# A change to a kernel

A Trainium2 kernel in raw Bass. Each change is traced through the code before it is run; then its result is given, and at the end why.

## The inputs

From the reference program:

~~~python
kernel_name = 'mk_xattn_seq_d1_seqx_r4_4a12cb'
~~~

The reference program's inputs, by name, type and shape:

~~~text
x: float32 [4, 512, 320]
ctx_2048: float32 [4, 512, 512]
fside_Bx4x4_0: float32 [4, 4, 4]
L0_xattn_w_q: float32 [320, 320]
L0_xattn_w_k: float32 [512, 320]
L0_xattn_w_v: float32 [512, 320]
L0_xattn_w_k_ip: float32 [512, 320]
L0_xattn_w_v_ip: float32 [512, 320]
L0_xattn_w_out: float32 [320, 320]
L0_xattn_b_out: float32 [320]
~~~

## The kernel

This version passes the check below. Parts that the changes do not touch are left out, as marked.

~~~python
import concourse.bass as bass
from concourse import mybir
from contextlib import ExitStack
def cross_attention_kernel(
    nc: bass.Bass,
    x: bass.AP,
    x_t: bass.AP,
    ctx_t: bass.AP,
    ctx_ip_t: bass.AP,
    bbox: bass.AP,
    w_q: bass.AP,
    w_k: bass.AP,
# ... lines 13 to 20 left out
):
# ... lines 22 to 26 left out
    B, S, D = x.shape
    C = ctx_t.shape[1]
    H, DH, NIP = 20, D // 20, 8
    T = ctx_t.shape[2] - NIP
    NEG = -10000.0
    GH = 4
    NG = H // GH
    NT = 4
    QT, KT = S // NT, T // NT
    HT = 128 // DH
    NC = C // 128
    TILES = [(t, min(128, D - 128 * t)) for t in range((D + 127) // 128)]
    ND = len(TILES)
    PAIRS = [(0, 0), (1, 0), (2, 0), (0, 1), (1, 1), (0, 2), (1, 2)]
    SR = DH * len(PAIRS)
    STEPS, SLOTS = NG * NT, GH
    UNITS = STEPS * SLOTS
# ... lines 44 to 58 stand in the diff
                + [("v", i) for i in range(NT)] + [("mt", 0)])
    EPILOGUE = [("pt", 0), ("pt", 1)] + [("oip", i) for i in range(ND)]
    PROJ = [("q", 0), ("k", 0), ("q", 1), ("k", 1), ("qk", 2)]
    NP = len(PROJ)
    def plan(has_last, has_next):
        def kept(task):
            if task[0] in NEXT or task in (("mt", 0), ("ips", 0)):
                return has_next
            return has_last or task[0] not in LAST
# ... lines 68 to 78 stand in the diff
        return b - 1 if task[0] in LAST else b
    class Turns:
        def __init__(self, tasks, half, odd):
            self.place = {task: n for n, task in enumerate(tasks)}
            self.half, self.odd, self.count = half, odd, len(tasks)
        def has(self, task):
            return task in self.place
        def bank(self, task):
            return (self.place[task] + self.odd) % 2
        def uses(self, task):
            return self.half + (self.place[task] + self.odd) // 2
        def done(self, task):
            return self.half * 2 + self.odd + self.place[task] + 1
    N0 = len(PROLOGUE)
    N1 = len(plan(False, True))
    NB = len(PLAN)
    assert NB % 2 == 0
    def turns(b, has_last, has_next):
        tasks = [plan(has_last, has_next)[at] for at in sorted(plan(has_last, has_next))]
        if not has_last:
            return Turns(tasks, N0 // 2, N0 % 2)
        return Turns(tasks, (N0 + N1) // 2 + (b - 1) * (NB // 2), (N0 + N1) % 2)
    PRO = Turns(PROLOGUE, 0, 0)
    before_end = N0 + N1 + (B - 2) * NB + len(plan(True, False))
    EPI = Turns(EPILOGUE, before_end // 2, before_end % 2)
    ctx = ExitStack()
    with ctx:
# ... lines 106 to 109 left out
        def sem(name):
            return ctx.enter_context(nc.semaphore(name))
        wq = sb("wq", [128, ND, D])
        wk = sb("wk", [128, NC, D])
        wv = sb("wv", [128, NC, D])
        wo = sb("wo", [128, ND, D])
# ... lines 116 to 119 left out
        xT = sb("xT", [128, ND, S])
        cT = sb("cT", [128, NC, T + NIP])
# ... lines 122 to 136 left out
        oT = sb("oT", [128, ND, S])
        xres = sb("xres", [128, NT, D])
        ob = sb("ob", [128, NT, D])
        tail_inv = sb("tail_inv", [128, S])
        tail_num = sb("tail_num", [128, S])
        cipT = sb("cipT", [128, NC, B * NIP])
# ... lines 143 to 148 left out
        ips = sb("ips", [128, NT, H * NIP])
# ... lines 150 to 165 left out
        pv_bank = [pb(f"pv_bank{i}") for i in range(2)]
        work = [pb(f"work{i}") for i in range(2)]
        tail_bank = mx_bank + st_bank
        x_in, c_in, xres_in = sem("x_in"), sem("c_in"), sem("xres_in")
        wq_in, wk_in, wv_in, wo_in = sem("wq_in"), sem("wk_in"), sem("wv_in"), sem("wo_in")
        wip_in, eye_in, box_in, cip_in, bias_in = (sem("wip_in"), sem("eye_in"), sem("box_in"),
                                                   sem("cip_in"), sem("bias_in"))
        zeroed_v, zeroed_p, idb_made = sem("zeroed_v"), sem("zeroed_p"), sem("idb_made")
        work_done = sem("work_done")
        work_free = [sem(f"work_free{i}") for i in range(2)]
        first_part = sem("first_part")
        parts_made = sem("parts_made")
        second_part = sem("second_part")
        parts_out = [sem(f"parts_out{i}") for i in range(NP)]
        stacked = [sem(f"stacked{t}") for t in range(ND)]
        values_made = sem("values_made")
        mx_done, mx_read = sem("mx_done"), sem("mx_read")
        m_step, m_parts = sem("m_step"), sem("m_parts")
        m_rows = sem("m_rows")
        st_done, exp_done, pv_done = sem("st_done"), sem("exp_done"), sem("pv_done")
        og_made, og_out = sem("og_made"), sem("og_out")
        placed = [sem(f"placed{t}") for t in range(ND)]
        den_in, den_inv, den_out, normed = sem("den_in"), sem("den_inv"), sem("den_out"), sem("normed")
        kip_first, kip_step, kip_parts, kip_out, kip_in = (sem("kip_first"), sem("kip_step"),
                                                           sem("kip_parts"), sem("kip_out"), sem("kip_in"))
        vip_out, vblocks_in, vb_made = sem("vip_out"), sem("vblocks_in"), sem("vb_made")
        box_step, mask_made = sem("box_step"), sem("mask_made")
        ip_masked, ip_max, ip_shifted, ip_exp, ip_step, ip_inv, ip_probs = (
            sem("ip_masked"), sem("ip_max"), sem("ip_shifted"), sem("ip_exp"), sem("ip_step"),
# ... lines 195 to 201 stand in the diff
        @block.sync
        def _(sp):
            def load_x(b):
                for t, rows in TILES:
                    sp.dma_start(xT[0:rows, t, :], x_t[b, 128 * t:128 * t + rows]).then_inc(x_in, 16)
            def load_ctx(b):
                sp.dma_start(cT[:, :, :], ctx_t[b].rearrange("(c p) n -> p c n", p=128)).then_inc(c_in, 16)
            def store_parts(i, b):
                sp.wait_ge(parts_made, NP * b + i + 1)
                if not (isinstance(b, int) and b == 0):
                    sp.wait_ge(stacked[i // 2], 16 * 2 * len(PAIRS) * b)
                sp.dma_start(parts_d[i].rearrange("i r s -> r i s"), parts[:, i]).then_inc(parts_out[i], 16)
            def fill_stack(kind, t, b, units_done, slots=range(len(PAIRS))):
                rows = TILES[t][1]
                tile, r = (2 * t + kind, 0) if rows == 128 else (NP - 1, kind * rows)
                stack, width = (qst, S) if kind == 0 else (kst, T)
                sp.wait_ge(parts_out[tile], 16 * (b + 1))
                if units_done is None:
# ... lines 220 to 231 left out
            def put_maxima(g, tn):
                which = ("mt", g)
                sp.wait_ge(work_free[tn.bank(which)], tn.uses(which) + 1)
                sp.dma_start(qst[SR:SR + 3, g * GH:(g + 1) * GH, :].rearrange("i h s -> i (h s)"),
                             mT[:, :]).then_inc(m_rows, 16)
            def place_output(b, g, tn=None):
                n = NG * b + g
                sp.wait_ge(og_made, n + 1)
                read = ("oip", g // 2)
                if g % 2 == 0 and tn is not None and tn.has(read):
                    sp.wait_ge(work_free[tn.bank(read)], tn.uses(read) + 1)
                sp.dma_start(og_d[g].rearrange("j c d s -> (j c d) s"), og[:, g % 2]).then_inc(og_out, 16)
                sp.wait_ge(og_out, 16 * (n + 1))
                t, r = g // 2, (g % 2) * GH * DH
                sp.dma_start(denc[:, g % 2, :], og_d[g, :, 1, 0].rearrange("j (r w) -> j r w", r=128 // GH)).then_inc(den_in, 16)
                sp.dma_start(num[r:r + GH * DH, t, :], og_d[g, :, 0]).then_inc(placed[t], 16)
            def spread_den(b, g):
# ... lines 249 to 251 left out
                sp.dma_start(den_d[g].rearrange("j (r w) -> j r w", r=128 // GH), denc[:, g % 2, :]).then_inc(den_out, 16)
                sp.wait_ge(den_out, 16 * (n + 1))
                sp.dma_start(den[r:r + GH * DH, t, :],
                             den_d[g].unsqueeze(1).broadcast_to([GH, DH, S])).then_inc(placed[t], 16)
            def load_residual(b):
                sp.dma_start(xres[:, :, :], x[b].rearrange("(n p) d -> p n d", p=QT)).then_inc(xres_in, 16)
            def store_output(b, i, tn):
                sp.wait_ge(work_free[tn.bank(("f", i))], tn.uses(("f", i)) + 1)
                sp.dma_start(out[b, i * QT:(i + 1) * QT], ob[:, i]).then_inc(stored, 16)
            def stack_ip_keys():
                sp.wait_ge(kip_parts, 1)
                for t, rows in TILES:
                    sp.dma_start(kip_d[:, 128 * t:128 * t + rows].rearrange("i r m -> r i m"),
                                 kipp[0:rows, :, t]).then_inc(kip_out, 16)
                sp.wait_ge(kip_out, 16 * ND)
                for slot, pair in enumerate(PAIRS):
                    sp.dma_start(kipst[slot * DH:(slot + 1) * DH, :, :],
                                 kip_d[pair[1]].rearrange("(h d) m -> d h m", d=DH)).then_inc(kip_in, 16)
            def store_ip_values(tn):
                sp.wait_ge(work_free[tn.bank(("vip", 0))], tn.uses(("vip", 0)) + 1)
                sp.dma_start(vip_d, vips[:, :]).then_inc(vip_out, 16)
            def lay_blocks():
                sp.wait_ge(vip_out, 16)
                sp.wait_ge(zeroed_p, 3)
                for h in range(H):
                    t, r = h // HT, h % (2 * HT) * NIP
                    sp.dma_start(vblocks[r:r + NIP, :, t, h % HT * DH:(h % HT + 1) * DH],
                                 vip_d.rearrange("(b k) c -> k b c", k=NIP)[:, :, h * DH:(h + 1) * DH]).then_inc(vblocks_in, 16)
            def iteration(b, has_last, has_next):
                tn = turns(b, has_last, has_next)
                for s in range(STEPS):
                    if s % 4 == 2 and tn.has(("mt", (s + 2) // 4 % NG)):
                        put_maxima((s + 2) // 4 % NG, tn)
                    if s == 0 and has_last:
                        place_output(b - 1, NG - 1)
                    if s == 1 and has_last:
                        fill_stacks(2, b, UNITS * b)
                    if s == 2 and has_last:
                        spread_den(b - 1, NG - 1)
                    if s > 4 and s % 4 == 0:
                        spread_den(b, s // 4 - 2)
                    if s == 3 and not has_last:
# ... lines 294 to 301 stand in the diff
                    if s == 17 and has_last:
                        for i in range(NT - 1 if has_next else NT):
                            store_output(b - 1, i, tn)
                        if not has_next:
                            load_residual(b)
                    if s == 8 and has_next:
                        fill_stacks(0, b + 1, UNITS * b + 32)
                        for i in range(2, NP):
                            store_parts(i, b + 1)
# ... lines 311 to 316 stand in the diff
                            sp.wait_ge(work_done, tn.done(("v", NT - 1)))
                            load_ctx(b + 2)
                    if s == STEPS - 1:
                        spread_den(b, NG - 2)
                if has_last and has_next:
                    store_output(b - 1, NT - 1, tn)
                if has_next:
                    load_residual(b)
            sp.dma_start(wq[:, 0:2, :], w_q[0:256].rearrange("(t p) d -> p t d", p=128)).then_inc(wq_in, 16)
            sp.dma_start(wq[0:TILES[-1][1], ND - 1, :], w_q[256:D]).then_inc(wq_in, 16)
            load_x(0)
            load_ctx(0)
            sp.dma_start(cipT[:, :, :], ctx_ip_t.rearrange("(c p) m -> p c m", p=128)).then_inc(cip_in, 16)
# ... lines 330 to 338 left out
            put_maxima(0, PRO)
# ... lines 340 to 344 left out
            for t, rows in TILES:
                sp.dma_start(wo[0:rows, t, :], w_out[128 * t:128 * t + rows]).then_inc(wo_in, 16)
            sp.dma_start(bias[:, :], b_out.unsqueeze(0).broadcast_to([128, D])).then_inc(bias_in, 16)
# ... lines 348 to 351 left out
            for i in range(NT):
                sp.wait_ge(tail_ob, i + 1)
                sp.dma_start(out[B - 1, i * QT:(i + 1) * QT], ob[:, i]).then_inc(stored, 16)
            sp.wait_ge(stored, 16 * NT * B)
            for t in range(ND):
                sp.wait_ge(stacked[t], 16 * 2 * len(PAIRS) * B)
        @block.tensor
# ... lines 359 to 395 stand in the diff
                elif kind in ("ips", "ips_first"):
                    if kind == "ips_first":
                        pe.wait_ge(kip_in, 16 * len(PAIRS))
                    for n in range(NT):
                        for j in range(GH):
                            h = i * GH + j
                            last = nc.tensor.matmul(bank[:, (n * GH + j) * NIP:(n * GH + j + 1) * NIP],
                                                    qst[0:SR, h, n * QT:(n + 1) * QT],
                                                    kipst[:, h, NIP * b:NIP * b + NIP],
                                                    start=True, stop=True)
                elif kind == "pt":
                    pe.wait_ge(ip_probs, b + 1)
                    cols = min(128, H * NIP - 128 * i)
                    for n in range(NT):
                        last = nc.tensor.transpose(bank[0:cols, n * QT:(n + 1) * QT],
                                                   ipp[:, n, 128 * i:128 * i + cols], idf[:, :])
                elif kind == "oip":
                    if i == 0:
                        taken(("pt", 0), tn)
                        taken(("pt", 1), tn)
                        pe.wait_ge(vb_made, b + 1)
# ... lines 417 to 443 stand in the diff
                i = UNITS * b + s * SLOTS + j
                if kt == 0 and j == 0:
                    pe.wait_ge(m_rows, 16 * (NG * b + g + 1))
                if not (isinstance(i, int) and i < 2):
                    pe.wait_ge(exp_done, i - 1)
                nc.tensor.matmul(st_bank[j % 2][0:KT, :], kst[:, h, kt * KT:(kt + 1) * KT], qst[:, h, :],
                                 start=True, stop=True).then_inc(st_done, 1)
            def mx(b, u, j):
                g, n = u // NT, u % NT
                h = g * GH + j
                i = UNITS * b + u * SLOTS + j
                if n == 0 and j == 0 and g % 2 == 0:
                    pe.wait_ge(stacked[g // 2], 16 * 2 * len(PAIRS) * (b + 1))
                if not (isinstance(i, int) and i < 2):
                    pe.wait_ge(mx_read, i - 1)
                nc.tensor.matmul(mx_bank[j % 2][:, 0:T], qst[0:SR, h, n * QT:(n + 1) * QT], kst[0:SR, h, :],
                                 start=True, stop=True).then_inc(mx_done, 1)
            def pv(b, s):
                g, kt = s // NT, s % NT
                if kt == 0:
                    pe.wait_ge(values_made, NG * b + g + 1)
                    earlier = NG * b + g - {0: 1, 1: 3}.get(g, 2)
                    if not (isinstance(earlier, int) and earlier < 0):
                        pe.wait_ge(og_made, earlier + 1)
                pe.wait_ge(exp_done, UNITS * b + (s + 1) * SLOTS)
                for j in range(GH):
                    last = nc.tensor.matmul(pv_bank[g % 2][32 * j:32 * (j + 1), :], vaug[:, kt, g * GH + j, :],
                                            P[:, s % 2, j, :], start=(kt == 0), stop=(kt == NT - 1))
# ... lines 472 to 478 stand in the diff
                        u = s + LEAD
                        if u < STEPS:
# ... lines 481 to 489 stand in the diff
            pe.wait_ge(zeroed_v, 4)
            pe.wait_ge(wq_in, 32)
            for which in PROLOGUE:
                if which == ("k", 0):
                    pe.wait_ge(wk_in, 16)
                if which == ("v", 0):
# ... lines 496 to 502 stand in the diff
            iteration(0, False, True)
            for b in range(1, B - 1):
                iteration(b, True, True)
            iteration(B - 1, True, False)
            for which in EPILOGUE[:2]:
                task(which, B - 1, EPI)
            pe.wait_ge(og_made, NG * B)
            pe.wait_ge(pick_made, 1)
            for c in (1, 0):
                nc.tensor.matmul(pv_bank[c][0:GH * DH, :], pick[:, c, :], og[:, (NG - 1) % 2, :],
                                 start=True, stop=True).then_inc(picked, 1)
            for which in EPILOGUE[2:]:
                task(which, B - 1, EPI)
            pe.wait_ge(mx_read, UNITS * B)
            pe.wait_ge(exp_done, UNITS * B)
            for t in range(ND):
                if t < ND - 1:
                    taken(("oip", t), EPI)
                for i in range(NT):
                    if t == ND - 1:
                        pe.wait_ge(tail_made, i + 1)
                    last = nc.tensor.matmul(tail_bank[i][:, 0:D], oT[:, t, i * QT:(i + 1) * QT], wo[:, t, :],
                                            start=(t == 0), stop=(t == ND - 1))
                    if t == ND - 1:
                        last.then_inc(tail_f, 1)
        @block.scalar
        def _(act):
            def copy_out(dst, src, which, tn):
                nc.scalar.activation(dst, src, ACT.Copy).then_inc(work_free[tn.bank(which)], 1)
            def task(which, b, tn):
                kind, i = which
                if kind in ("oip", "f"):
                    return
                bank = work[tn.bank(which)]
                act.wait_ge(work_done, tn.done(which))
                if which in PROJ:
                    n = PROJ.index(which)
                    if not (isinstance(b, int) and b == 0):
                        act.wait_ge(parts_out[n], 16 * b)
                    nc.scalar.activation(parts[:, n, 0, :], bank[:, :], ACT.Copy).then_inc(first_part, 1)
                elif kind == "v":
                    if i == 0 and not (isinstance(b, int) and b == 0):
                        act.wait_ge(values_made, NG * b)
                    copy_out(vst[:, i, :], bank[0:KT, 0:D], which, tn)
                elif kind == "mt":
                    n = NG * b + i
                    if not (isinstance(n, int) and n == 0):
                        act.wait_ge(m_rows, 16 * n)
                    copy_out(mT[:, :], bank[:, :].bitcast(bf16)[0:3 * GH * NT, 0:128], which, tn)
                elif kind in ("ips", "ips_first"):
                    if not (isinstance(b, int) and b == 0):
                        act.wait_ge(ip_masked, b)
                    nc.scalar.activation(ips[:, :, i * GH * NIP:(i + 1) * GH * NIP],
                                         bank[:, 0:NT * GH * NIP].rearrange("p (n c) -> p n c", n=NT),
                                         ACT.Copy, scale=SCALE).then_inc(work_free[tn.bank(which)], 1)
                elif kind == "pt":
                    cols = min(128, H * NIP - 128 * i)
                    copy_out(pT[0:cols, i, :], bank[0:cols, :], which, tn)
                elif kind == "kip":
                    for t, rows in TILES:
                        nc.scalar.activation(kipp[0:rows, 0, t], bank[0:rows, t * B * NIP:(t + 1) * B * NIP],
                                             ACT.Copy).then_inc(kip_first, 1)
                elif kind == "vip":
                    copy_out(vips[:, :], bank[0:B * NIP, 0:D], which, tn)
            def exp(b, s, j):
                i = UNITS * b + s * SLOTS + j
                act.wait_ge(st_done, i + 1)
                step = STEPS * b + s
                if j == 0 and not (isinstance(step, int) and step < 2):
                    act.wait_ge(pv_done, step - 1)
                nc.scalar.activation(P[:, s % 2, j, :], st_bank[j % 2][0:KT, :], ACT.Exp,
                                     scale=SCALE).then_inc(exp_done, 1)
            def take_output(b, g):
                n = NG * b + g
                act.wait_ge(pv_done, NT * (n + 1))
                earlier = n - {0: 1, 1: 3}.get(g, 2)
                if not (isinstance(earlier, int) and earlier < 0):
                    act.wait_ge(og_out, 16 * (earlier + 1))
# ... lines 581 to 592 stand in the diff
                        if (s, j) == (17, 0):
                            act.wait_ge(ip_shifted, b + 1)
                            nc.scalar.activation(ipp[:, :, :], ipp[:, :, :], ACT.Exp).then_inc(ip_exp, 1)
                take_output(b, NG - 1)
            act.dma_start(wk[:, :, :], w_k.rearrange("(c p) d -> p c d", p=128)).then_inc(wk_in, 16)
            act.dma_start(boxes[:, :, :, :].rearrange("p b m c -> p (b m c)"),
                          bbox.rearrange("b m c -> (b m c)").unsqueeze(0).broadcast_to([128, B * 16])).then_inc(box_in, 16)
            act.dma_start(gxy[:, :, :], grid.rearrange("(n p) c -> p n c", p=QT)).then_inc(box_in, 16)
            act.wait_ge(c_in, 16)
            act.dma_start(wip[:, :, :], w_k_ip.rearrange("(c p) d -> p c d", p=128)).then_inc(wip_in, 16)
            act.dma_start(wv[:, :, :], w_v.rearrange("(c p) d -> p c d", p=128)).then_inc(wv_in, 16)
            for which in PROLOGUE:
                task(which, 0, PRO)
                if which == ("v", 0):
                    act.dma_start(wip[:, :, :], w_v_ip.rearrange("(c p) d -> p c d", p=128)).then_inc(wip_in, 16)
# ... lines 608 to 611 left out
            for which in EPILOGUE:
                task(which, B - 1, EPI)
        @block.vector
        def _(dve):
            def task(which, b, tn):
                kind, i = which
                if kind not in ("q", "k", "qk", "oip", "f", "kip"):
                    return
                bank = work[tn.bank(which)]
                free = work_free[tn.bank(which)]
                if which in PROJ:
                    p = PROJ.index(which)
                    n = NP * b + p
                    dve.wait_ge(first_part, n + 1)
                    if not (isinstance(n, int) and n < 2):
                        dve.wait_ge(parts_made, n if p == 0 else n - 1)
                    nc.vector.tensor_tensor(resid[:, p % 2, :], bank[:, :], parts[:, p, 0, :],
                                            ALU.subtract).then_inc(free, 1)
                    dve.wait_ge(free, tn.uses(which) + 1)
                    nc.vector.tensor_copy(parts[:, p, 1, :], resid[:, p % 2, :]).then_inc(second_part, 1)
                elif kind == "oip":
                    rows = TILES[i][1]
                    dve.wait_ge(work_done, tn.done(which))
                    dve.wait_ge(normed, ND * b + i + 1)
                    nc.vector.tensor_tensor(oT[0:rows, i, :], bank[0:rows, :], num[0:rows, i, :],
                                            ALU.add).then_inc(free, 1)
                elif kind == "f":
                    dve.wait_ge(work_done, tn.done(which))
                    if i == 0:
                        dve.wait_ge(res_made, b + 1)
                        if not (isinstance(b, int) and b == 0):
                            dve.wait_ge(stored, 16 * NT * b)
                    nc.vector.tensor_tensor(ob[:, i, :], bank[:, 0:D], xres[:, i, :], ALU.add).then_inc(free, 1)
                elif kind == "kip":
                    w = B * NIP
                    dve.wait_ge(kip_first, ND)
                    for t, rows in TILES:
                        nc.vector.tensor_tensor(kipr[0:rows, t], bank[0:rows, t * w:(t + 1) * w],
                                                kipp[0:rows, 0, t], ALU.subtract).then_inc(kip_step, 1)
                    dve.wait_ge(kip_step, ND)
                    for t, rows in TILES:
                        nc.vector.tensor_copy(kipp[0:rows, 1, t], kipr[0:rows, t]).then_inc(kip_step, 1)
                    dve.wait_ge(kip_step, 2 * ND)
                    for t, rows in TILES:
                        last = nc.vector.tensor_tensor(kipp[0:rows, 2, t], kipr[0:rows, t], kipp[0:rows, 1, t], ALU.subtract)
                        if t < ND - 1:
                            last.then_inc(kip_step, 1)
                    last.then_inc(kip_parts, 1)
                    dve.wait_ge(kip_parts, 1)
                    nc.vector.memset(kipr[0:1, 0, 0:1], 0.0).then_inc(free, 1)
            def row_max(b, u, j):
                n = u % NT
                i = UNITS * b + u * SLOTS + j
# ... lines 665 to 667 left out
            def cut_maxima(b, g):
                n = NG * b + g
                w = GH * NT
                dve.wait_ge(mx_read, UNITS * b + (g + 1) * NT * SLOTS)
                nc.vector.tensor_scalar(mparts[:, 0:w], mrow[:, :], -1.0, None, ALU.mult).then_inc(m_step, 1)
                dve.wait_ge(m_step, 3 * n + 1)
                nc.vector.scalar_tensor_tensor(out=mres[:, :], in0=mrow[:, :], scalar=-1.0, in1=mparts[:, 0:w],
                                               op0=ALU.mult, op1=ALU.subtract).then_inc(m_step, 1)
                dve.wait_ge(m_step, 3 * n + 2)
                nc.vector.tensor_copy(mparts[:, w:2 * w], mres[:, :]).then_inc(m_step, 1)
                dve.wait_ge(m_step, 3 * n + 3)
                nc.vector.tensor_tensor(mparts[:, 2 * w:3 * w], mres[:, :], mparts[:, w:2 * w],
                                        ALU.subtract).then_inc(m_parts, 1)
            def invert_den(b, g):
                dve.wait_ge(den_in, 16 * (NG * b + g + 1))
# ... lines 683 to 689 stand in the diff
                        if u < STEPS:
                            row_max(b, u, j)
                        elif has_next:
                            row_max(b + 1, u - STEPS, j)
                        if j == SLOTS - 1 and s % NT == 1:
                            if u < STEPS:
# ... lines 696 to 703 stand in the diff
                        if s > 4 and (s % NT, j) == (3, 2):
                            invert_den(b, s // NT - 1)
                        if (s, j) == (16, 0):
                            dve.wait_ge(ip_masked, b + 1)
                            nc.vector.tensor_reduce(ipmax[:, :], ipp[:, :, :].rearrange("p n (h k) -> p (n h) k", k=NIP),
                                                    axis=AX.X, op=ALU.max).then_inc(ip_max, 1)
                        if (s, j) == (18, 0):
                            dve.wait_ge(ip_exp, b + 1)
                            nc.vector.tensor_reduce(ipden[:, :], ipp[:, :, :].rearrange("p n (h k) -> p (n h) k", k=NIP),
                                                    axis=AX.X, op=ALU.add).then_inc(ip_step, 1)
                            dve.wait_ge(ip_step, b + 1)
                            nc.vector.reciprocal(ipden[:, :], ipden[:, :]).then_inc(ip_inv, 1)
            for padded in (xT, wq, wo, oT):
                nc.vector.memset(padded[TILES[-1][1]:128, ND - 1, :], 0.0).then_inc(zeroed_v, 1)
# ... lines 718 to 725 left out
            nc.vector.tensor_tensor(cmp[:, 0], cmp[:, 0], cmp[:, 1], ALU.mult).then_inc(box_step, 1)
            nc.vector.tensor_tensor(cmp[:, 2], cmp[:, 2], cmp[:, 3], ALU.mult).then_inc(box_step, 1)
            dve.wait_ge(box_step, 4 * B + 2)
            nc.vector.tensor_tensor(cmp[:, 0], cmp[:, 0], cmp[:, 2], ALU.mult).then_inc(box_step, 1)
# ... lines 730 to 733 left out
            nc.vector.tensor_scalar(mask_rows[:, :, 4:8], inside, 1.0, -NEG, ALU.subtract, ALU.mult).then_inc(mask_made, 1)
            dve.wait_ge(box_step, 4 * B + 4)
            nc.vector.tensor_scalar(mask_rows[:, :, 0:4], anyin[:, :].unsqueeze(2).broadcast_to([128, B * NT, 4]),
                                    NEG, None, ALU.mult).then_inc(mask_made, 1)
            for which in PROLOGUE:
# ... lines 739 to 741 left out
                if which[0] == "v":
                    for j in range(SLOTS):
                        row_max(0, which[1], j)
                if which == ("mt", 0):
                    cut_maxima(0, 0)
                task(which, 0, PRO)
            for u in range(NT, LEAD):
                for j in range(SLOTS):
                    row_max(0, u, j)
            iteration(0, False, True)
# ... lines 752 to 764 stand in the diff
                dve.wait_ge(tail_f, i + 1)
# ... lines 766 to 782 stand in the diff
                n = NP * b + p
                pool.wait_ge(second_part, n + 1)
                if not (isinstance(b, int) and b == 0):
                    pool.wait_ge(parts_out[p], 16 * b)
                nc.gpsimd.tensor_tensor(out=parts[:, p, 2, :], in0=resid[:, p % 2, :], in1=parts[:, p, 1, :],
                                        op=ALU.subtract).then_inc(parts_made, 1)
            def lay_values(b, g, tn):
                if g == 0:
                    for i in (NT - 2, NT - 1):
                        pool.wait_ge(work_free[tn.bank(("v", i))], tn.uses(("v", i)) + 1)
                if not (isinstance(b, int) and b == 0):
                    pool.wait_ge(pv_done, STEPS * (b - 1) + NT * (g + 1))
                nc.gpsimd.tensor_copy(
                    vaug[:, :, g * GH:(g + 1) * GH, 0:DH],
                    vst[:, :, g * GH * DH:(g + 1) * GH * DH].rearrange("p n (h d) -> p n h d", d=DH)).then_inc(values_made, 1)
            def normalise(b, t):
                rows = TILES[t][1]
                pool.wait_ge(placed[t], (b + 1) * (64 if t < 2 else 32))
                nc.gpsimd.tensor_tensor(out=num[0:rows, t], in0=num[0:rows, t], in1=den[0:rows, t],
                                        op=ALU.mult).then_inc(normed, 1)
            def add_bias(b):
                pool.wait_ge(xres_in, 16 * (b + 1))
                nc.gpsimd.tensor_tensor(out=xres[:, :, :], in0=xres[:, :, :],
                                        in1=bias[:, :].unsqueeze(1).broadcast_to([128, NT, D]),
                                        op=ALU.add).then_inc(res_made, 1)
            heads = ipp[:, :, :].rearrange("p n (h k) -> p (n h) k", k=NIP)
            def mask_scores(b, tn):
                pool.wait_ge(work_free[tn.bank(("ips", 4))], tn.uses(("ips", 4)) + 1)
                if tn.has(("pt", 1)):
                    pool.wait_ge(work_done, tn.done(("pt", 1)))
                for n in range(NT):
                    last = nc.gpsimd.tensor_tensor(
# ... lines 815 to 817 left out
                last.then_inc(ip_masked, 1)
# ... lines 819 to 822 left out
            def probabilities(b):
                pool.wait_ge(ip_inv, b + 1)
                nc.gpsimd.tensor_tensor(out=heads, in0=heads, in1=ipden[:, :].unsqueeze(2).broadcast_to([128, NT * H, NIP]),
                                        op=ALU.mult).then_inc(ip_probs, 1)
            def lay_ip_values(b, tn):
                if isinstance(b, int) and b == 0:
                    pool.wait_ge(vblocks_in, 16 * H)
                if tn.has(("oip", 2)):
                    pool.wait_ge(work_done, tn.done(("oip", 2)))
# ... lines 832 to 890 left out
        args.append(nc.dram_tensor(name, a.shape, _mybir.dt.from_np(a.dtype), kind="ExternalInput").ap())
# ... lines 892 to 914 left out
~~~

## The check

Each version is built for the chip and then run in the instruction-level simulator with its race detector on. The run must end, and the outputs must be finite and agree with the reference within bounds. A version can fail by a data race, a semaphore race, a deadlock, NaN or inf, wrong values, a read of memory that it has not written, or a refusal by the build. The simulator fills memory that was never written with NaN and refuses most reads of bytes that still belong to an earlier tile.

## Change 1, to the kernel above

~~~diff
--- before.py
+++ after.py
@@ -44,15 +44,14 @@
     LEAD = 6
     SCALE = float(DH) ** -0.5
     PLAN = {
-        (0, 3): ("q", 0), (1, 1): ("pt", 0), (1, 3): ("k", 0), (2, 2): ("mt", 1), (2, 3): ("ips", 1),
-        (3, 1): ("q", 1), (4, 1): ("pt", 1), (4, 3): ("k", 1), (5, 1): ("oip", 0), (6, 2): ("mt", 2),
-        (6, 3): ("ips", 2), (7, 1): ("qk", 2), (7, 3): ("oip", 1), (8, 2): ("oip", 2),
-        (9, 1): ("v", 0), (10, 2): ("mt", 3), (10, 1): ("f", 0), (10, 3): ("ips", 3),
-        (11, 1): ("v", 1), (12, 2): ("f", 1), (13, 1): ("v", 2), (14, 2): ("mt", 4),
-        (14, 3): ("ips", 4), (15, 1): ("v", 3), (16, 1): ("f", 2), (18, 2): ("mt", 0),
-        (18, 3): ("ips", 0), (19, 3): ("f", 3),
+        1: ("q", 0), 4: ("k", 0), 8: ("pt", 0), 10: ("mt", 1), 11: ("ips", 1), 12: ("pt", 1),
+        13: ("q", 1), 16: ("k", 1), 21: ("oip", 0), 22: ("qk", 2), 26: ("mt", 2), 27: ("ips", 2),
+        29: ("oip", 1), 34: ("oip", 2), 36: ("f", 0), 39: ("f", 1), 42: ("mt", 3), 43: ("ips", 3),
+        44: ("v", 0), 48: ("v", 1), 52: ("v", 2), 58: ("mt", 4), 59: ("ips", 4), 60: ("v", 3),
+        65: ("f", 2), 69: ("f", 3), 74: ("mt", 0), 75: ("ips", 0),
     }
-    FIRST = {(3, 3): ("vip", 0), (5, 1): ("ips_first", 0)}
+    FIRST = {21: ("ips_first", 0), 36: ("vip", 0)}
+    PIECES = {"q": ND, "k": NC, "qk": NC, "v": NC, "f": ND, "vip": NC}
     NEXT = ("q", "k", "qk", "v")
     LAST = ("pt", "oip", "f")
     PROLOGUE = ([("q", 0), ("k", 0), ("q", 1), ("k", 1), ("qk", 2), ("kip", 0)]
@@ -68,11 +67,16 @@
         kept_tasks = {at: task for at, task in PLAN.items() if kept(task)}
         if not has_last:
             kept_tasks.update(FIRST)
-            kept_tasks[5, 3] = kept_tasks.pop((2, 3))
+            kept_tasks[29] = kept_tasks.pop(11)
         if not has_next:
-            for early, late in (((11, 1), (12, 2)), ((13, 1), (16, 1)), ((15, 1), (19, 3))):
-                kept_tasks[early] = kept_tasks.pop(late)
+            kept_tasks[44] = kept_tasks.pop(65)
+            kept_tasks[48] = kept_tasks.pop(69)
         return kept_tasks
+    def by_piece(has_last, has_next):
+        return {at + c: (task, c) for at, task in plan(has_last, has_next).items()
+                for c in range(PIECES.get(task[0], 1))}
+    def by_end(has_last, has_next):
+        return {at + PIECES.get(task[0], 1) - 1: task for at, task in plan(has_last, has_next).items()}
     def batch_of(task, b):
         if task[0] in NEXT or task in (("mt", 0), ("ips", 0)):
             return b + 1
@@ -195,7 +199,8 @@
             sem("ip_inv"), sem("ip_probs"))
         res_made, stored = sem("res_made"), sem("stored")
         pick_made = sem("pick_made")
-        picked, tail_step, tail_made, tail_f, tail_ob = (sem("picked"), sem("tail_step"), sem("tail_made"),
+        picked, tail_inverted, tail_normed, tail_made, tail_f, tail_ob = (
+            sem("picked"), sem("tail_inverted"), sem("tail_normed"), sem("tail_made"),
                                                          sem("tail_f"), sem("tail_ob"))
         wip = sb("wip", [128, NC, D])
         block = ctx.enter_context(nc.Block())
@@ -294,8 +299,8 @@
                         store_ip_values(tn)
                     if s == 5 and not has_last:
                         lay_blocks()
-                    if s % 4 == 1 and s > 4:
-                        place_output(b, s // 4 - 1, tn)
+                    if s == 17:
+                        place_output(b, 3, tn)
                     if s == 4 and has_next:
                         store_parts(0, b + 1)
                         store_parts(1, b + 1)
@@ -311,6 +316,8 @@
                     if s == 8 and has_next and not (isinstance(b, int) and b == B - 2):
                         sp.wait_ge(work_done, tn.done(("qk", 2)))
                         load_x(b + 2)
+                    if s in (6, 10, 14):
+                        place_output(b, s // 4 - 1, tn)
                     if s == 16 and has_next:
                         fill_stacks(1, b + 1, UNITS * b + 64)
                         if not (isinstance(b, int) and b == B - 2):
@@ -359,37 +366,32 @@
         def _(pe):
             def taken(task, tn):
                 pe.wait_ge(work_free[tn.bank(task)], tn.uses(task) + 1)
-            def task(which, b, tn):
+            def piece(which, c, b, tn):
                 kind, i = which
                 bank = work[tn.bank(which)]
                 uses = tn.uses(which)
-                if not (isinstance(uses, int) and uses == 0):
+                ends = c == PIECES.get(kind, 1) - 1
+                if c == 0 and not (isinstance(uses, int) and uses == 0):
                     pe.wait_ge(work_free[tn.bank(which)], uses)
                 if kind == "q":
-                    if i == 0:
+                    if i == 0 and c == 0:
                         pe.wait_ge(x_in, 16 * ND * (b + 1))
-                    for c in range(ND):
-                        last = nc.tensor.matmul(bank[:, :], wq[:, c, 128 * i:128 * (i + 1)],
-                                                xT[:, c, :], start=(c == 0), stop=(c == ND - 1))
+                    last = nc.tensor.matmul(bank[:, :], wq[:, c, 128 * i:128 * (i + 1)],
+                                            xT[:, c, :], start=(c == 0), stop=ends)
                 elif kind == "k":
-                    if i == 0:
+                    if i == 0 and c == 0:
                         pe.wait_ge(c_in, 16 * (b + 1))
-                    for c in range(NC):
-                        last = nc.tensor.matmul(bank[:, :], wk[:, c, 128 * i:128 * (i + 1)],
-                                                cT[:, c, :], start=(c == 0), stop=(c == NC - 1))
+                    last = nc.tensor.matmul(bank[:, :], wk[:, c, 128 * i:128 * (i + 1)],
+                                            cT[:, c, :], start=(c == 0), stop=ends)
                 elif kind == "qk":
-                    for c in range(NC):
-                        if c < ND:
-                            nc.tensor.matmul(bank[0:64, :], wq[:, c, 128 * i:D], xT[:, c, :],
-                                             start=(c == 0), stop=(c == ND - 1))
-                        last = nc.tensor.matmul(bank[64:128, :], wk[:, c, 128 * i:D], cT[:, c, :],
-                                                start=(c == 0), stop=(c == NC - 1))
+                    if c < ND:
+                        nc.tensor.matmul(bank[0:64, :], wq[:, c, 128 * i:D], xT[:, c, :],
+                                         start=(c == 0), stop=(c == ND - 1))
+                    last = nc.tensor.matmul(bank[64:128, :], wk[:, c, 128 * i:D], cT[:, c, :],
+                                            start=(c == 0), stop=ends)
                 elif kind == "v":
-                    for c in range(NC):
-                        if tn is PRO:
-                            mx(0, i, c)
-                        last = nc.tensor.matmul(bank[0:KT, 0:D], cT[:, c, i * KT:(i + 1) * KT], wv[:, c, :],
-                                                start=(c == 0), stop=(c == NC - 1))
+                    last = nc.tensor.matmul(bank[0:KT, 0:D], cT[:, c, i * KT:(i + 1) * KT], wv[:, c, :],
+                                            start=(c == 0), stop=ends)
                 elif kind == "mt":
                     pe.wait_ge(m_parts, NG * b + i + 1)
                     last = nc.tensor.transpose(bank[:, :].bitcast(bf16)[0:3 * GH * NT, 0:128], mparts[:, :], idb[:, :])
@@ -417,27 +419,30 @@
                     last = nc.tensor.matmul(bank[0:TILES[i][1], :], vb[:, i, 0:TILES[i][1]], pT[:, i // 2, :],
                                             start=True, stop=True)
                 elif kind == "f":
-                    if i == 0:
+                    if i == 0 and c == 0:
                         pe.wait_ge(wo_in, 16 * ND)
                         for t in range(ND):
                             taken(("oip", t), tn)
-                    for t in range(ND):
-                        last = nc.tensor.matmul(bank[:, 0:D], oT[:, t, i * QT:(i + 1) * QT], wo[:, t, :],
-                                                start=(t == 0), stop=(t == ND - 1))
+                    last = nc.tensor.matmul(bank[:, 0:D], oT[:, c, i * QT:(i + 1) * QT], wo[:, c, :],
+                                            start=(c == 0), stop=ends)
                 elif kind == "kip":
                     pe.wait_ge(cip_in, 16)
                     pe.wait_ge(wip_in, 16)
                     for t, rows in TILES:
-                        for c in range(NC):
+                        for cc in range(NC):
                             last = nc.tensor.matmul(bank[0:rows, t * B * NIP:(t + 1) * B * NIP],
-                                                    wip[:, c, 128 * t:128 * t + rows], cipT[:, c, :],
-                                                    start=(c == 0), stop=(c == NC - 1))
+                                                    wip[:, cc, 128 * t:128 * t + rows], cipT[:, cc, :],
+                                                    start=(cc == 0), stop=(cc == NC - 1))
                 elif kind == "vip":
-                    pe.wait_ge(wip_in, 32)
-                    for c in range(NC):
-                        last = nc.tensor.matmul(bank[0:B * NIP, 0:D], cipT[:, c, :], wip[:, c, :],
-                                                start=(c == 0), stop=(c == NC - 1))
-                last.then_inc(work_done, 1)
+                    if c == 0:
+                        pe.wait_ge(wip_in, 32)
+                    last = nc.tensor.matmul(bank[0:B * NIP, 0:D], cipT[:, c, :], wip[:, c, :],
+                                            start=(c == 0), stop=ends)
+                if ends:
+                    last.then_inc(work_done, 1)
+            def task(which, b, tn):
+                for c in range(PIECES.get(which[0], 1)):
+                    piece(which, c, b, tn)
             def st(b, s, j):
                 g, kt = s // NT, s % NT
                 h = g * GH + j
@@ -472,7 +477,7 @@
                 last.then_inc(pv_done, 1)
             def iteration(b, has_last, has_next):
                 tn = turns(b, has_last, has_next)
-                tasks = plan(has_last, has_next)
+                pieces = by_piece(has_last, has_next)
                 for s in range(STEPS):
                     for j in range(SLOTS):
                         st(b, s, j)
@@ -481,9 +486,9 @@
                             mx(b, u, j)
                         elif has_next:
                             mx(b + 1, u - STEPS, j)
-                        if (s, j) in tasks:
-                            which = tasks[s, j]
-                            task(which, batch_of(which, b), tn)
+                        if s * SLOTS + j in pieces:
+                            which, c = pieces[s * SLOTS + j]
+                            piece(which, c, batch_of(which, b), tn)
                         if j == 1 and s > 0:
                             pv(b, s - 1)
                 pv(b, STEPS - 1)
@@ -496,7 +501,10 @@
                     pe.wait_ge(wv_in, 16)
                 if which == ("mt", 0):
                     pe.wait_ge(idb_made, 1)
-                task(which, 0, PRO)
+                for c in range(PIECES.get(which[0], 1)):
+                    if which[0] == "v":
+                        mx(0, which[1], c)
+                    piece(which, c, 0, PRO)
             for u in range(NT, LEAD):
                 for j in range(SLOTS):
                     mx(0, u, j)
@@ -581,12 +589,12 @@
                 nc.scalar.activation(og[:, g % 2, :], pv_bank[g % 2][:, :], ACT.Copy).then_inc(og_made, 1)
             def iteration(b, has_last, has_next):
                 tn = turns(b, has_last, has_next)
-                tasks = plan(has_last, has_next)
+                tasks = by_end(has_last, has_next)
                 for s in range(STEPS):
                     for j in range(SLOTS):
                         exp(b, s, j)
-                        if (s, j) in tasks:
-                            which = tasks[s, j]
+                        if s * SLOTS + j in tasks:
+                            which = tasks[s * SLOTS + j]
                             task(which, batch_of(which, b), tn)
                         if j == 2 and s > 0 and s % NT == 0:
                             take_output(b, s // NT - 1)
@@ -683,7 +691,7 @@
                 nc.vector.reciprocal(denc[:, g % 2, :], denc[:, g % 2, :]).then_inc(den_inv, 1)
             def iteration(b, has_last, has_next):
                 tn = turns(b, has_last, has_next)
-                tasks = plan(has_last, has_next)
+                tasks = by_end(has_last, has_next)
                 for s in range(STEPS):
                     for j in range(SLOTS):
                         u = s + LEAD
@@ -696,8 +704,8 @@
                                 cut_maxima(b, u // NT)
                             elif has_next:
                                 cut_maxima(b + 1, u // NT - NG)
-                        if (s, j) in tasks:
-                            which = tasks[s, j]
+                        if s * SLOTS + j in tasks:
+                            which = tasks[s * SLOTS + j]
                             task(which, batch_of(which, b), tn)
                         if (s, j) == (2, 2) and has_last:
                             invert_den(b - 1, NG - 1)
@@ -752,13 +760,15 @@
             for b in range(1, B - 1):
                 iteration(b, True, True)
             iteration(B - 1, True, False)
+            def tail_invert(i):
+                q = slice(i * QT, (i + 1) * QT)
+                nc.vector.reciprocal(tail_inv[0:rows, q], pv_bank[1][0:rows, q]).then_inc(tail_inverted, 1)
             def tail_heads(i):
-                q, rows = slice(i * QT, (i + 1) * QT), GH * DH
-                nc.vector.reciprocal(tail_inv[0:rows, q], pv_bank[1][0:rows, q]).then_inc(tail_step, 1)
-                dve.wait_ge(tail_step, 2 * i + 1)
+                q = slice(i * QT, (i + 1) * QT)
+                dve.wait_ge(tail_inverted, i + 1)
                 nc.vector.tensor_tensor(tail_num[0:rows, q], pv_bank[0][0:rows, q], tail_inv[0:rows, q],
-                                        ALU.mult).then_inc(tail_step, 1)
-                dve.wait_ge(tail_step, 2 * i + 2)
+                                        ALU.mult).then_inc(tail_normed, 1)
+                dve.wait_ge(tail_normed, i + 1)
                 nc.vector.tensor_tensor(oT[0:rows, ND - 1, q], work[EPI.bank(("oip", ND - 1))][0:rows, q],
                                         tail_num[0:rows, q], ALU.add).then_inc(tail_made, 1)
             def tail_output(i):
@@ -766,17 +776,26 @@
                 nc.vector.tensor_tensor(ob[:, i, :], tail_bank[i][:, 0:D], xres[:, i, :], ALU.add).then_inc(tail_ob, 1)
             nc.vector.tensor_copy(pick[:, :, :].rearrange("p c (j d) -> p c j d", j=GH),
                                   idf[:, :].rearrange("p (j c d) -> p c j d", c=2, d=DH)).then_inc(pick_made, 1)
+            rows = GH * DH
+            dve.wait_ge(picked, 1)
+            tail_invert(0)
+            tail_invert(1)
             task(("oip", 0), B - 1, EPI)
+            task(("oip", 1), B - 1, EPI)
             dve.wait_ge(picked, 2)
             dve.wait_ge(work_done, EPI.done(("oip", ND - 1)))
             tail_heads(0)
-            task(("oip", 1), B - 1, EPI)
+            tail_heads(1)
+            tail_invert(2)
             dve.wait_ge(res_made, B)
             dve.wait_ge(stored, 16 * NT * (B - 1))
-            for i in range(1, NT):
-                tail_heads(i)
-                tail_output(i - 1)
-            tail_output(NT - 1)
+            tail_output(0)
+            tail_heads(2)
+            tail_invert(3)
+            tail_output(1)
+            tail_heads(3)
+            tail_output(2)
+            tail_output(3)
         @block.gpsimd
         def _(pool):
             def cut(p, b, tn):
~~~

### Trace

**Step 1. The diff, hunk by hunk.**
- PLAN, FIRST, PIECES: keys become `s * SLOTS + j`; long tasks are spread over several units. FIRST puts `ips_first` at 21 and `vip` at 36. This touches the `work` banks, `work_done` and `work_free`.
- `plan`: iteration 0 moves `ips 1` to 29; the last iteration moves `f 2`, `f 3` to 44 and 48. `by_piece` and `by_end` are new.
- Semaphores: `tail_step` is split into `tail_inverted` and `tail_normed`.
- SP: `place_output` moves from s = 5, 9, 13 to s = 6, 10, 14; s = 17 stays.
- PE: `task` becomes `piece`, with one K-chunk per unit and `work_done` on the last piece; the prologue's `mx` moves outside it.
- ACT and DVE iterate over `by_end`.
- DVE tail: reciprocals are hoisted and the order of heads and outputs changes.

**Step 2. Spans in PLAN.** Do two accumulations overlap in the unit numbering? Seven pairs filling fewer than 128 rows, tiles with a 64-row remainder (`bank[0:64, :]`, `wq[:, c, 128 * i:D]`) and `w_q[256:D]` give D = 320, DH = 16, ND = 3. The prologue's `mx(0, i, c)` for c in range(NC) must match DVE's four `row_max` per `v`, so NC = 4.

The spans are q0 1–3, k0 4–7, pt0 8, mt1 10, ips1 11, pt1 12, q1 13–15, k1 16–19, oip0 21, qk 22–25, mt2 26, ips2 27, oip1 29, oip2 34, f0 36–38, f1 39–41, mt3 42, ips3 43, v0 44–47, v1 48–51, v2 52–55, mt4 58, ips4 59, v3 60–63, f2 65–67, f3 69–71, mt0 74, ips0 75. None overlap. There are 28 tasks, so `NB % 2 == 0` holds. In iteration 0, `ips_first` 21, `qk` 22–25, `ips 1` 29 and `vip` 36–39 do not collide either. Each accumulation stays alone in its bank, as the Trainium skill's PSUM page asks for groups opened with `first_mm`. `qk` keeps two groups in different quadrants, which that page calls independent.

**Step 3. Bank turnover.** Can a first piece wait on something later in its own queue? Task n waits for task n−2 in the same bank. For mt2 at 26 that is oip0, freed by DVE at 21; for ips2 at 27 it is qk, freed by DVE at 25. For f0 at 36 it is oip1, freed after 29. No cycle arises from the banks themselves.

**Step 4. Moved `place_output`.** Does anything starve or get overwritten? SP at s = 6 places g = 0; DVE inverts it at (7, 2); SP spreads it at s = 8. For g = 1: 10, (11, 2), 12. For g = 2: 14, (15, 2), 16. `take_output` for g = 2, at s = 12, needs `og_out` of g = 0, placed at s = 6. `denc[:, 0]` is rewritten for g = 2 at s = 14, after `spread_den(b, 0)` at s = 8 has waited on `den_out`. In steady iterations this closes.

**Step 5. Moved `vip` in iteration 0.** SP code whose position depends on `vip` was not moved:
`if s == 3 and not has_last:` / `store_ip_values(tn)`, and inside it
`sp.wait_ge(work_free[tn.bank(("vip", 0))], tn.uses(("vip", 0)) + 1)`.

`vip` used to stand at (3, 3), unit 15; now its pieces are units 36 to 39, s = 9. Could the wait be met early by some other task's increment? `vip` is tenth after index 0 in iteration 0's order (q0, k0, mt1, q1, k1, ips_first, qk, mt2, ips2, ips1, vip). `uses + 1` counts every release of that bank up to and including `vip`'s own, and releases of a bank are sequential because each later task waits for the earlier ones. So only ACT's `copy_out(vips[:, :], ...)` meets it, and ACT issues that at unit 39 after `work_done` from PE's unit 39.

SP therefore stands at its s = 3 until PE has run unit 39. Does PE need anything from SP that comes after s = 3 before unit 39?

**Step 6. PE's needs up to unit 39.** `st` holds
`if kt == 0 and j == 0: pe.wait_ge(m_rows, 16 * (NG * b + g + 1))`.
With b = 0:
- s = 0, g = 0: needs 16. `put_maxima(0, PRO)` supplies it.
- s = 4, g = 1: needs 32. SP at s = 2 runs `put_maxima((2 + 2) // 4)` = `put_maxima(1)`, before the blocking wait. Its task mt1 is at unit 10, so this is met.
- s = 8, g = 2: needs 48. The supplier is `put_maxima(2)`, which SP runs when `s % 4 == 2`, at s = 6.

SP's s = 6 follows s = 3 in the same in-order program. PE issues `st(0, 8, 0)` at unit 32, ahead of `vip`'s first piece at unit 36. Only `put_maxima` increments `m_rows` in the printed lines, and each call adds 16.

The circle is: PE at unit 32 waits for `m_rows >= 48`; SP would start that DMA at s = 6 but waits at s = 3 for `vip`'s release; ACT would release it at unit 39 but needs `work_done` from PE's unit 39; PE is held at unit 32. Nothing outside breaks it. In the earlier code `vip` at unit 15 came before unit 32, so the circle was open.

**Step 7. Could another engine stop it sooner or otherwise?** Before unit 32, iteration 0 uses q, k, qk for batch 1. Their ACT waits `parts_out[n] >= 16` belong to prologue stores, whose calls stand in left-out lines. SP's store of batch 1's parts at s = 4 is also held, but nothing of PE's needs it before unit 32. Pool's iteration is left out; whatever it does, it issues no `m_rows` increment. `ips_first` at 21 waits on `kip_in`; the call of `stack_ip_keys` is not shown. Any stall there would also be a hang.

**Step 8. Remaining places, briefly.** The DVE tail: `picked` 1 comes from c = 1, which writes `pv_bank[1]`, the bank the reciprocals read, so the early `tail_invert` reads the right bank. PE's second pick matmul is in `pv_bank[0]`, another bank. `tail_inverted >= i + 1` is met by the i-th reciprocal, since inverts run in order 0, 1, 2, 3. `tail_made` order is kept, and each `tail_output(i)` follows `tail_heads(i)`. `rows` is bound before the first call. The last iteration's f2, f3 at 44 and 48 end before SP's stores at s = 17. No fault is found here, and the run does not get this far.

**Step 9. Weighing.** The one finding does not depend on timing: in iteration 0, `store_ip_values` at SP's s = 3 blocks `put_maxima(2)`, on which PE's unit 32 depends, while `vip` sits at units 36 to 39. No race was found earlier in the changed code. The forecast is a deadlock in the first iteration, with PE on `m_rows`, SP on `work_free`, and ACT and DVE behind them.

Verdict before the run: it deadlocks (chance of passing: 3 in 100).

### Result

The version deadlocked.

~~~text
DeadlockException: Deadlock detected!
simulate(): machine quiescent with 23 timeline(s) still parked — deadlock:
  core 0 I-1018: parked on SemWait { wait: SyncWait { sync_type: semaphore, id: 134, ant_name: Some("m_rows"), wait_mode: sem_ge_imm, wait_value: Some(48), wait_reg: None }, receive_overhead_ns: 12 }
  core 0 I-152: parked on SemWait { wait: SyncWait { sync_type: semaphore, id: 117, ant_name: Some("work_free1"), wait_mode: sem_ge_imm, wait_value: Some(11), wait_reg: None }, receive_overhead_ns: 0 }
  core 0 I-3313: parked on SemWait { wait: SyncWait { sync_type: semaphore, id: 135, ant_name: Some("st_done"), wait_mode: sem_ge_imm, wait_value: Some(33), wait_reg: None }, receive_overhead_ns: 4 }
  core 0 I-4431: parked on SemWait { wait: SyncWait { sync_type: semaphore, id: 143, ant_name: Some("den_in"), wait_mode: sem_ge_imm, wait_value: Some(16), wait_reg: None }, receive_overhead_ns: 7 }
[cut]
~~~

## Trying a fix

Step 6 found this circle. I-1018 waits for `m_rows` 48, which `put_maxima(2)` supplies; I-152 waits for `work_free1` 11 in `store_ip_values(tn)`. SP's store, and `lay_blocks()` behind it, must follow `vip`'s new units 36 to 39; the message is cut.

~~~diff
--- before.py
+++ after.py
@@ -296,7 +296,7 @@
                     if s > 4 and s % 4 == 0:
                         spread_den(b, s // 4 - 2)
-                    if s == 3 and not has_last:
+                    if s == 9 and not has_last:
                         store_ip_values(tn)
-                    if s == 5 and not has_last:
+                    if s == 11 and not has_last:
                         lay_blocks()
                     if s == 17:
~~~

SP now issues `put_maxima(2)` at s = 6 before it waits for `vip`, so PE passes unit 32 and reaches unit 39. The next maxima are needed only at unit 48. `lay_blocks()` still follows the store. The main risk is Pool's left-out call of `lay_ip_values`, which waits for `vblocks_in`; its wait for `oip` 2 suggests a late place. Races in the moved tasks or the tail, hidden by the deadlock, are the other risk. Chance of passing: 82 in 100.

The patched version passed the check.

The run confirms that `store_ip_values` and `lay_blocks` may stand at s = 9 and s = 11; Pool's left-out call of `lay_ip_values`, a guess in the forecast, caused no hang. The patched version was not run on a chip. The patch cures the fault and adds no wait: it moves two calls of iteration 0 and keeps the whole change. The laying of `vblocks` was already late, because the change itself moved `vip` to units 36 to 39. The tail's new order passed, but was not tested alone.

## Why change 1 failed

SP's program is in order, so a wait holds back every later DMA call of that queue, related or not. A wait on a task is safe only where that task's engine can reach it without those later calls. `s == 3` was chosen for `vip` at `(3, 3)`, unit 15, ahead of PE's first need, at unit 32, of an SP call behind that wait; that order protected the lines before the change.

The circle lies in the program's own waits, so a chip would hang too; the Trainium skill's hang page names an unsatisfiable set of semaphore waits as a cause.

The trace in hindsight. The forecast was right, and steps 5 and 6 decided it. ACT's `mt` copy for group 3 also waits for `m_rows` 48, but ACT is parked earlier, in `exp(0, 8, 0)`, so the 48 is PE's, as step 6 held.

Step 7 leans on left-out lines, among them Pool's iteration and the call of `stack_ip_keys`. The first result settles the latter, since PE got past unit 21 and stopped at unit 32. Step 8's tail order was not reached in that run. The patched version keeps that tail and passed the check, and no second fault showed.

To carry over. When a producer task is moved later in one engine's schedule, find every other queue's wait on it that stayed at its old place, and check that nothing behind that wait is needed by the producer's engine, directly or through another engine, before the new place.
